# Gated tanh recurrence multiplied by a routed mixture-of-experts layer, plus residual

A Trainium2 kernel in raw Bass, and a series of changes to it. Each change is traced through the code, then its result is given.

The kernel walks the sequence in blocks of 32 scan steps. `run_bodies` gives every compute engine the same structure: the steps of one block, interleaved by slot number with projection, feed-forward and output work of the block and its neighbours. In the scan, VectorE multiplies the state by `ps_A` into `ps_z`, and ScalarE writes the tanh into the ring `h`. TensorE sums the ring into `ps_y`, while GpSimd, VectorE and ScalarE also serve the other work. The eight PSUM banks are fixed: `bank[0]` and `bank[1]` take numbered fills alternately, counted by `bank_filled` and `bank_drained`, and `ps_acc` has `acc_filled` and `acc_drained`. All order between engines comes from explicit semaphores, and the sync engine issues the loads and stores.

## The inputs

The reference program's inputs, by name, type and shape:

~~~text
L0_attn_x: float32 [4, 4096, 512]
L0_attn_w_in: float32 [1024, 512]
L0_attn_b_in: float32 [1024]
L0_attn_A: float32 [512, 64]
L0_attn_Bm: float32 [512, 64]
L0_attn_Cm: float32 [512, 64]
L0_attn_Dv: float32 [512]
L0_attn_w_out: float32 [512, 512]
L0_attn_b_out: float32 [512]
L0_attn_g_norm: float32 [512]
L0_ffn_W_enc: float32 [512, 1024]
L0_ffn_b_enc: float32 [1024]
L0_ffn_W_s2c: float32 [1024, 64]
L0_ffn_b_s2c: float32 [64]
L0_ffn_Wr: float32 [64, 8]
L0_ffn_br: float32 [8]
L0_ffn_W1: float32 [8, 64, 512]
L0_ffn_b1: float32 [8, 512]
L0_ffn_W2: float32 [8, 512, 64]
L0_ffn_b2: float32 [8, 64]
L0_ffn_W_c2s: float32 [64, 1024]
L0_ffn_b_c2s: float32 [1024]
L0_ffn_W_dec: float32 [1024, 512]
L0_ffn_b_dec: float32 [512]
L0_ffn_ln_g: float32 [512]
L0_ffn_ln_b: float32 [512]
~~~

## The kernel

This version passes the check below. Parts that the changes do not touch are left out, as marked.

~~~python
from contextlib import ExitStack
import numpy as np
import concourse.bass as bass
from concourse import mybir
F32 = mybir.dt.float32
ALU = mybir.AluOpType
ACT = mybir.ActivationFunctionType
AX = mybir.AxisListType
P = 128
B = 4
D = 512
S = 64
SP = 32
F = S // SP
STEPS = 32
QUAD = 4
NQ = STEPS // QUAD
CK = 4
RING = 8
KD = D // P
H = 1024
KH = H // P
M = 64
MA = M + 1
E = 8
EH = 512
T2 = 2 * P
NFILL = 34
LN_EPS = 1e-5
RMS_EPS = 1e-6
FILL_ENC, FILL_FIN, FILL_XT, FILL_WIN, FILL_CONTE, FILL_W1, FILL_C2S, FILL_DEC = 0, 4, 6, 8, 10, 14, 30, 33
SP_CHUNK = (-10, 0, 9, 10, 12, 12, 12, 12)
SP_X = -31
SP_STORE_SCRATCH = -17
SP_RESIDUAL = (36, 48)
SP_STORE_OUT = 55
POOL_PROJ_SCALE = -25
POOL_GATE_MUL = -3
POOL_DEC_SCALE = (32, 35)
POOL_DEC_SILU = (38, 40)
POOL_FIN_SKIP = 31
POOL_FIN_GATE = 36
POOL_FIN_ADD = (53, 59)
ACT_PROJ_NORM = -24.5
ACT_PROJ_EVAC = (-24.5, -23.5)
ACT_GATE_SIG = -4
ACT_SPIKES = (0.5, 2.5, 3.5, 4.5)
ACT_CONTT_COPY = 5.5
ACT_LOGITS_COPY = 6.5
ACT_ROUTE_SIG = 9.5
ACT_SCALE_CONT = (9.5, 10.5)
ACT_CONTET_COPY = (11.5, 11.5, 12.5, 12.5)
ACT_GATET_COPY = 12.5
ACT_RELU = (13.5, 13.5, 14.5, 14.5, 15.5, 15.5, 16.5, 16.5, 17.5, 17.5, 18.5, 19.5, 20, 20.5, 21.5, 21.5)
ACT_EO_COPY = 22.5
ACT_SPIKES_AGAIN = (23.5, 24.5, 25.5, 25.5)
ACT_DEC_SIG = (35.5, 39)
ACT_FIN_EVAC = 38
PE_Y = (5, 15, 18, 22, 29, 32, 34, 36)
PE_PROJ_TRANSPOSE = (-22, -21)
PE_PROJ_IN = (-20, -18)
PE_ENCODE = (2, 4, 4, 4)
PE_CONTROLLER = 6
PE_ROUTER = 8
PE_CONTET = (17, 17, 18, 18)
PE_GATET = 18
PE_EXPERTS = (19, 19, 19, 19, 19, 20, 22, 24, 28)
PE_TO_SPIKES = (31, 31, 31, 31)
PE_DECODE = (33, 33)
PE_FIN_TRANSPOSE = 39
PE_FIN_OUT = 41
DVE_PROJ_STATS = -25.5
DVE_PROJ_EVAC = (-21.25, -20.25)
DVE_ROUTE = (7.25, 7.5, 7.75, 7.75, 8, 8.25, 9, 9.75)
DVE_ROUTE_GATE = 10
DVE_DEC_STATS = (28.75, 31.75)
DVE_DEC_CENTRE = (30.75, 36.75)
DVE_DEC_NORM = (32.75, 37.75)
DVE_FIN_Y = 34.75
DVE_FIN_MUL = 40.5
DVE_PROJ_AGGR = -25.5
DVE_DEC_AGGR = (29.75, 33.75)
def build(nc, x, w_inT, b_in, A_T, B_T, Cm, Dv, w_outT, b_out, g_norm, W_enc, b_enc, W_s2c, b_s2c,
          Wr, br, W1, b1, W2, b2, W_c2s, b_c2s, W_dec, b_dec, ln_g, ln_b, out):
    NB = x.shape[1] // (2 * STEPS)
    LAST = NB - 1
    LT = NB * STEPS
    x_rows = x.rearrange("b (i m j q) d -> i j m b (q d)", m=NQ, j=QUAD, q=2)
    out_rows = out.rearrange("b (i m j q) d -> i j m b (q d)", m=NQ, j=QUAD, q=2)
    scratch = nc.dram_tensor("x_proj_scratch", (B, LT, D), F32, kind="Internal").ap()
    scratch_rows = scratch.rearrange("b (i m j) d -> i j m b d", m=NQ, j=QUAD)
    scratch_chunk = scratch.rearrange("b (i c t) d -> i c b (t d)", c=STEPS // CK, t=CK)
    with ExitStack() as ctx:
        def sb(name, shape):
            return ctx.enter_context(nc.sbuf_tensor(name, shape, F32))
        def pb(name, shape):
            return ctx.enter_context(nc.psum_tensor(name, shape, F32))
        def sem(name):
            return ctx.enter_context(nc.semaphore(name))
        w_in = sb("w_in", [P, KD, 2 * D])
        w_out = sb("w_out", [P, KD, D])
        w_enc = sb("w_enc", [P, KD, H])
        w_s2c = sb("w_s2c", [P, KH, M])
        w_r = sb("w_r", [P, E + M])
        w_1 = sb("w_1", [P, E, EH])
        w_2 = sb("w_2", [P, E * EH // P, M])
        w_c2s = sb("w_c2s", [P, H])
        w_dec = sb("w_dec", [P, KH, D])
        bt = sb("bt", [P, F, D])
        bias_rows = sb("bias_rows", [P, D])
        ones = sb("ones", [P, P])
        b_in_all = sb("b_in_all", [P, 2 * D])
        ln_g_all = sb("ln_g_all", [P, D])
        ln_b_all = sb("ln_b_all", [P, D])
        dv_all = sb("dv_all", [P, D])
        b_enc_col = sb("b_enc_col", [P, KH])
        b_c2s_col = sb("b_c2s_col", [P, KH])
        g_col = sb("g_col", [P, KD])
        cont_bias = sb("cont_bias", [P, 1])
        ident = sb("ident", [P, P])
        before = sb("before", [P, E, E])
        c_wide = sb("c_wide", [P, F, 2 * SP - 4])
# ... lines 123 to 130 left out
        xres = sb("xres", [P, D])
        xnT = sb("xnT", [P, 2, KD, 2, P])
        xp = sb("xp", [P, 2, D])
        gt = sb("gt", [P, 2, D])
        wide = sb("wide", [P, KH, T2])
        conte = sb("conte", [P, 2, E, MA])
        hT = sb("hT", [P, 2, 2 * T2])
# ... lines 138 to 151 left out
        d_r = sb("d_r", [P, 2])
        eoT = hT[:, 0, 0:T2]
        contT = hT[:, 1, 0:T2]
        gateT = w_1[96:96 + E, 0, 0:T2]
# ... lines 156 to 159 left out
        o = conte_flat[:, 0:D]
        oT = conte_flat[:, D:2 * D].rearrange("p (k t) -> p k t", k=KD)
        hidden = [hT[:, 0, :], hT[:, 1, :], conte_flat[:, 0:2 * T2], conte_flat[:, 2 * T2:4 * T2]]
        ps_A = pb("ps_A", [P, F, D])
        ps_z = pb("ps_z", [P, F, D])
        ps_y = pb("ps_y", [P, D])
        bank = [pb("bank0", [P, D]), pb("bank1", [P, D])]
        ps_acc = pb("ps_acc", [P, D])
        eo_acc = ps_acc[:, 0:T2]
# ... lines 169 to 185 left out
        acc_filled = sem("acc_filled")
        acc_drained = sem("acc_drained")
        u_ready = sem("u_ready")
        m_done = sem("m_done")
# ... lines 190 to 203 left out
        contT_ready = sem("contT_ready")
        contT_copied = sem("contT_copied")
        gateT_ready = sem("gateT_ready")
        gateT_copied = sem("gateT_copied")
        logits_ready = sem("logits_ready")
        logits_copied = sem("logits_copied")
        route_steps = sem("route_steps")
        weight_ready = sem("weight_ready")
        gate_ready = sem("gate_ready")
        conte_ready = sem("conte_ready")
        eo_ready = sem("eo_ready")
        eo_copied = sem("eo_copied")
        d_stats_done = sem("d_stats_done")
        d_scale_steps = sem("d_scale_steps")
        d_centred = sem("d_centred")
        g_sigmoid = sem("g_sigmoid")
        t1_ready = sem("t1_ready")
        o_ready = sem("o_ready")
        g_times_s = sem("g_times_s")
        tile_ready = sem("tile_ready")
        residual_loaded = sem("residual_loaded")
        n_loads = [0]
        def fill_number(blk, k):
            if isinstance(blk, int) and blk == 0:
                return 4 + k - (2 if k >= FILL_XT else 0)
            if isinstance(blk, int) and blk == LAST:
                return NFILL * blk + 2 + k - (4 if k >= FILL_CONTE else 0)
            return NFILL * blk + 2 + k
        def fill_count(n_or_blk, k):
            if isinstance(n_or_blk, int):
                return fill_number(n_or_blk, k) // 2 + 1
            return (NFILL // 2) * n_or_blk + (2 + k) // 2 + 1
        def proj_fill(blk, k):
            if isinstance(blk, int) and blk == 0:
                return None, (k - FILL_XT if k < FILL_WIN else 2 + k - FILL_WIN)
            return blk - 1, k
        def fin_fill(blk, k):
            if isinstance(blk, int) and blk == LAST:
                return None, NFILL * (LAST + 1) - 2 + k - FILL_FIN
            return blk + 1, k
        def count_of(at):
            body, k = at
            return k // 2 + 1 if body is None else fill_count(body, k)
        def wait_filled(eng, at):
            eng.wait_ge(bank_filled[at[1] % 2], count_of(at))
        def wait_drained(eng, at):
            eng.wait_ge(bank_drained[at[1] % 2], count_of(at))
        def wait_free(eng, at):
            if at[0] is None and at[1] < 2:
                return
            eng.wait_ge(bank_drained[at[1] % 2], count_of(at) - 1)
        def filled(ins, at):
            ins.then_inc(bank_filled[at[1] % 2], 1)
        def drained(ins, at):
            ins.then_inc(bank_drained[at[1] % 2], 1)
        dec_out = [bank[1], ps_acc]
        def wait_dec_filled(eng, blk, q):
            if q == 0:
                wait_filled(eng, (blk, FILL_DEC))
            else:
                eng.wait_ge(acc_filled, 2 * blk + 2)
        def wait_dec_drained(eng, blk, q):
            if q == 0:
                wait_drained(eng, (blk, FILL_DEC))
            else:
                eng.wait_ge(acc_drained, 2 * blk + 2)
        C2S_FILL = [FILL_C2S, FILL_C2S + 1, None, FILL_C2S + 2]
        def sg_number(blk, tile):
            if tile is None:
                return 0 if isinstance(blk, int) and blk == 0 else 3 * blk - 2
            if isinstance(blk, int) and blk == LAST:
                return 3 * blk + 1 + tile
            return 3 * blk + 2 + tile
        block = ctx.enter_context(nc.Block())
        def run_bodies(eng, steps, between, parts=1):
            def body(blk, par):
                for n in range(STEPS * parts):
                    slot = n / parts
                    steps(blk, slot)
                    if not is_first(blk):
                        between(blk - 1, 1 - par, slot + STEPS)
                    between(blk, par, slot)
                    if not is_last(blk):
                        between(blk + 1, 1 - par, slot - STEPS)
            body(0, 0)
            with eng.Fori(0, (LAST - 1) // 2) as pair:
                body(2 * pair + 1, 1)
                body(2 * pair + 2, 0)
            body(LAST, LAST % 2)
            for n in range(STEPS * parts):
                between(LAST, LAST % 2, STEPS + n / parts)
        def is_first(blk):
            return isinstance(blk, int) and blk == 0
        def is_last(blk):
            return isinstance(blk, int) and blk == LAST
        @block.sync
        def _(sp):
            def load(dst, src):
                sp.dma_start(dst, src).then_inc(weights_loaded, 16)
                n_loads[0] += 1
            def load_x(blk):
                if not is_first(blk):
                    for q in range(2):
                        wait_drained(sp, proj_fill(0 if isinstance(blk, int) and blk == 1 else blk - 1, FILL_XT + q))
                for j in range(QUAD):
                    sp.dma_start(xbuf[32 * j:32 * j + 32, :, :].rearrange("p q d -> p (q d)"),
                                 x_rows[blk, j]).then_inc(x_loaded, 16)
            def load_residual(blk, q):
                if not (is_first(blk) and q == 0):
                    sp.wait_ge(tile_ready, 1 + 2 * blk + q)
                for j in range(QUAD):
                    sp.dma_start(xres[32 * j:32 * j + 32, :],
                                 x_rows[blk, j][:, :, D * q:D * q + D]).then_inc(residual_loaded, 16)
            def store_scratch(blk, par):
                wait_drained(sp, proj_fill(blk, FILL_WIN))
                for j in range(QUAD):
                    sp.dma_start(scratch_rows[blk, j], xp[32 * j:32 * j + 32, par, :]
                                 ).then_inc(scratch_stored, 16)
            def load_chunk(blk, c):
                if not (is_first(blk) and c < 2):
                    sp.wait_ge(u_ready, STEPS * blk + CK * (c - 1))
                if c == 0:
                    sp.wait_ge(scratch_stored, 16 * QUAD * (blk + 1))
                for b in range(B):
                    sp.dma_start(xb[SP * b:SP * b + SP, c % 2, :, :].rearrange("p t d -> p (t d)"),
                                 scratch_chunk[blk, c, b].partition_broadcast(SP)
                                 ).then_inc(chunk_loaded[c % 2], 16)
            def store_out(blk):
                sp.wait_ge(tile_ready, 1 + 2 * blk + 2)
                for j in range(QUAD):
                    sp.dma_start(out_rows[blk, j],
                                 g[32 * j:32 * j + 32, :, :].rearrange("p q d -> p (q d)")
                                 ).then_inc(out_stored, 16)
            load_x(0)
            load(g_col[:, :], g_norm)
            load(w_in[:, :, :], w_inT.rearrange("(k p) n -> p k n", p=P))
            load(b_in_all[:, :], b_in.partition_broadcast(P))
            for b in range(B):
                load(h[SP * b:SP * b + SP, 0, :, :], A_T.rearrange("(f s) d -> s f d", f=F))
                load(bt[SP * b:SP * b + SP, :, :], B_T.rearrange("(f s) d -> s f d", f=F))
            load(h[:, 1, 0, 0:KD * S].rearrange("p (k s) -> p k s", k=KD), Cm.rearrange("(k p) s -> p k s", p=P))
            load(w_enc[:, :, :], W_enc.rearrange("(k p) n -> p k n", p=P))
            load(b_enc_col[:, :], b_enc)
            load(w_s2c[:, :, :], W_s2c.rearrange("(k p) n -> p k n", p=P))
            load(bias_rows[0:1, :], b_dec.partition_broadcast(1))
            load(bias_rows[32:33, :], b_out.partition_broadcast(1))
            for q in range(2):
                load(br_row[:, (E + M) * q:(E + M) * q + E], br.partition_broadcast(1))
            load(cont_bias[0:M, :], b_s2c)
            for half in range(2):
                load(w_r[M * half:M * half + M, 0:E], Wr)
            load(w_1[0:M, :, :], W1.rearrange("e m h -> m e h"))
            load(w_1[M:MA, :, :].rearrange("p e h -> p (e h)"), b1.rearrange("e h -> (e h)").partition_broadcast(1))
            load(w_2[:, :, :], W2.rearrange("e (t p) m -> p (e t) m", p=P))
            load(bias_2, b2)
            for half in range(2):
                load(w_c2s[M * half:M * half + M, :], W_c2s)
            load(b_c2s_col[:, :], b_c2s)
            load(w_dec[:, :, :], W_dec.rearrange("(k p) n -> p k n", p=P))
            load(w_out[:, :, :], w_outT.rearrange("(k p) n -> p k n", p=P))
            load(ln_g_all[:, :], ln_g.partition_broadcast(P))
            load(ln_b_all[:, :], ln_b.partition_broadcast(P))
            load(dv_all[:, :], Dv.partition_broadcast(P))
            store_scratch(0, 0)
            load_chunk(0, 0)
            def between(blk, par, slot):
                for c in range(STEPS // CK):
                    if slot == SP_CHUNK[c]:
                        load_chunk(blk, c)
                if slot == SP_X:
                    load_x(blk)
                if slot == SP_STORE_SCRATCH:
                    store_scratch(blk, par)
                for q in range(2):
                    if slot == SP_RESIDUAL[q]:
                        load_residual(blk, q)
                if slot == SP_STORE_OUT:
                    store_out(blk)
# ... lines 382 to 384 left out
        ALL_LOADED = 16 * n_loads[0]
        @block.gpsimd
        def _(pool):
# ... lines 388 to 398 left out
            def step(blk, slot):
                tau = int(slot)
                c = tau // CK
                if tau % CK == 0:
                    pool.wait_ge(chunk_loaded[c % 2], 16 * B * (4 * blk + c // 2 + 1))
                if not (is_first(blk) and tau < 2):
                    pool.wait_ge(z_ready, 2 * STEPS * blk + 2 * tau - 2)
                xt = xb[:, c % 2, tau % CK, :].unsqueeze(1).to_broadcast([P, F, D])
# ... lines 407 to 409 left out
                def link(ins):
                    ins.then_inc(p_scale_steps, 1)
                    n[0] += 1
                def wait_link():
                    pool.wait_ge(p_scale_steps, 8 * blk + n[0])
# ... lines 415 to 429 left out
            def gate_mul(blk, par):
                pool.wait_ge(gate_sigmoid, blk + 1)
                pool.tensor_tensor(gt[:, par, :], gt[:, par, :], sg[:, :], ALU.mult).then_inc(sg_used, 1)
# ... lines 433 to 439 left out
            def dec_silu(blk, q):
                pool.wait_ge(g_sigmoid, 2 * blk + q + 1)
                pool.tensor_tensor(g[:, q, :], g[:, q, :], sg[:, :], ALU.mult).then_inc(sg_used, 1)
            def fin_skip(blk, par):
                pool.wait_ge(eo_ready, blk + 1)
                pool.tensor_tensor(o, xp[:, par, :], dv_all[:, :], ALU.mult).then_inc(t1_ready, 1)
            def fin_gate(blk, par):
                pool.wait_ge(y_taken, blk + 1)
                pool.tensor_tensor(o, o, gt[:, par, :], ALU.mult).then_inc(o_ready, 1)
            def fin_add(blk, q):
                if q == 0:
                    pool.wait_ge(g_times_s, blk + 1)
                else:
                    wait_drained(pool, fin_fill(blk, FILL_FIN + 1))
                pool.wait_ge(residual_loaded, 16 * QUAD * (2 * blk + q + 1))
                pool.tensor_tensor(g[:, q, :], g[:, q, :], xres[:, :], ALU.add).then_inc(tile_ready, 1)
# ... lines 456 to 458 left out
            def between(blk, par, slot):
                if slot == POOL_PROJ_SCALE:
                    proj_scale(blk)
                if slot == POOL_GATE_MUL:
                    gate_mul(blk, par)
                for q in range(2):
                    if slot == POOL_DEC_SCALE[q]:
                        dec_scale(blk, q)
                    if slot == POOL_DEC_SILU[q]:
                        dec_silu(blk, q)
                if slot == POOL_FIN_SKIP:
                    fin_skip(blk, par)
                if slot == POOL_FIN_GATE:
                    fin_gate(blk, par)
                for q in range(2):
                    if slot == POOL_FIN_ADD[q]:
                        fin_add(blk, q)
            run_bodies(pool, step, between)
        @block.scalar
        def _(act):
            def tanh(blk, slot):
                tau = int(slot)
                f = int(F * (slot - tau))
                act.wait_ge(z_ready, 2 * STEPS * blk + 2 * tau + f + 1)
                if f == 0 and tau % QUAD == 0 and not (is_first(blk) and tau < RING):
                    act.wait_ge(y_done, NQ * blk + tau // QUAD - 1)
                act.activation(h[:, tau % RING, f, :], ps_z[:, f, :], ACT.Tanh).then_inc(h_ready, 1)
            def proj_norm(blk):
                act.wait_ge(p_scale_steps, 8 * blk + 8)
                for q in range(2):
                    act.activation(xbuf[:, q, :], xbuf[:, q, :], ACT.Identity, bias=p_nm[:, q:q + 1],
                                   scale=p_r[:, q:q + 1]).then_inc(p_normed, 1)
            def proj_evac(blk, par, q):
                at = proj_fill(blk, FILL_XT + q)
                wait_filled(act, at)
                drained(act.activation(xnT[:, par, :, q, :],
                                       bank[q][:, :].rearrange("p (k t) -> p k t", k=KD), ACT.Copy), at)
            def gate_sig(blk, par):
                wait_drained(act, proj_fill(blk, FILL_WIN + 1))
                if not is_first(blk):
                    act.wait_ge(sg_used, sg_number(blk, None))
                act.activation(sg[:, :], gt[:, par, :], ACT.Sigmoid).then_inc(gate_sigmoid, 1)
# ... lines 501 to 506 left out
            def spikes(blk, k):
                at = (blk, FILL_ENC + k)
                wait_filled(act, at)
                drained(sigmoids(bank[k % 2], k, b_enc_col), at)
            def spikes_again(blk, k):
                if C2S_FILL[k] is None:
                    act.wait_ge(acc_filled, 2 * blk + 1)
                    sigmoids(ps_acc, k, b_c2s_col).then_inc(acc_drained, 1)
                else:
                    at = (blk, C2S_FILL[k])
                    wait_filled(act, at)
                    drained(sigmoids(bank[at[1] % 2], k, b_c2s_col), at)
            def contT_copy(blk):
                act.wait_ge(contT_ready, blk + 1)
                act.activation(contT, contT_acc, ACT.Identity, bias=cont_bias[:, :]).then_inc(contT_copied, 1)
            def logits_copy(blk):
                act.wait_ge(logits_ready, blk + 1)
                act.activation(logit[:, :, :], logit_acc, ACT.Copy).then_inc(logits_copied, 1)
            def route_sig(blk):
                act.wait_ge(route_steps, 8 * blk + 8)
                act.activation(weight, margin, ACT.Sigmoid).then_inc(weight_ready, 1)
            def scale_cont(blk, q):
                if q == 0:
                    act.wait_ge(gate_ready, blk + 1)
                    if not is_first(blk):
                        wait_filled(act, fin_fill(blk - 1, FILL_FIN + 1))
                act.activation(conte[:, q, :, M], gate[:, q, :], ACT.Copy)
                for e in range(E):
                    ins = act.activation(conte[:, q, e, 0:M], cont_acc[:, q, :], ACT.Copy,
                                         scale=gate[:, q, e:e + 1])
                ins.then_inc(conte_ready, 1)
            def gateT_copy(blk):
                act.wait_ge(gateT_ready, blk + 1)
                act.activation(gateT, gateT_acc, ACT.Copy).then_inc(gateT_copied, 1)
            def conteT_copy(blk, k):
                at = (blk, FILL_CONTE + k)
                wait_filled(act, at)
                drained(act.activation(conteT[:, 2 * k:2 * k + 2, :],
                                       bank[k % 2][0:MA, :].rearrange("p (e t) -> p e t", e=2), ACT.Copy), at)
            def relu(blk, n):
                at = (blk, FILL_W1 + n)
                wait_filled(act, at)
                drained(act.activation(hidden[n % 4], bank[n % 2][:, :], ACT.Relu), at)
            def eo_copy(blk):
                act.wait_ge(eo_ready, blk + 1)
                act.activation(eoT, eo_acc, ACT.Copy).then_inc(eo_copied, 1)
            def dec_sig(blk, q):
                wait_dec_drained(act, blk, q)
                act.wait_ge(sg_used, sg_number(blk, q))
                act.activation(sg[:, :], g[:, q, :], ACT.Sigmoid).then_inc(g_sigmoid, 1)
            def fin_evac(blk):
                at = fin_fill(blk, FILL_FIN)
                wait_filled(act, at)
                drained(act.activation(oT, bank[0][:, :].rearrange("p (k t) -> p k t", k=KD), ACT.Copy), at)
            act.wait_ge(weights_loaded, ALL_LOADED)
            act.wait_ge(pool_made, 8)
            for half in range(2):
                rows = slice(M * half, M * half + M)
                act.activation(w_r[rows, E:E + M], ident[rows, rows], ACT.Copy)
            act.activation(ps_A[:, 0, :], h[:, 0, 0, :], ACT.Copy)
            act.activation(ps_A[:, 1, :], h[:, 0, 1, :], ACT.Copy).then_inc(ready, 1)
            proj_norm(0)
            proj_evac(0, 0, 0)
            proj_evac(0, 0, 1)
            gate_sig(0, 0)
            def between(blk, par, slot):
                if slot == ACT_PROJ_NORM:
                    proj_norm(blk)
                for q in range(2):
                    if slot == ACT_PROJ_EVAC[q]:
                        proj_evac(blk, par, q)
                if slot == ACT_GATE_SIG:
                    gate_sig(blk, par)
                for k in range(4):
                    if slot == ACT_SPIKES[k]:
                        spikes(blk, k)
                if slot == ACT_CONTT_COPY:
                    contT_copy(blk)
                if slot == ACT_LOGITS_COPY:
                    logits_copy(blk)
                if slot == ACT_ROUTE_SIG:
                    route_sig(blk)
                for q in range(2):
                    if slot == ACT_SCALE_CONT[q]:
                        scale_cont(blk, q)
                for k in range(4):
                    if slot == ACT_CONTET_COPY[k]:
                        conteT_copy(blk, k)
                if slot == ACT_GATET_COPY:
                    gateT_copy(blk)
                for n in range(16):
                    if slot == ACT_RELU[n]:
                        relu(blk, n)
                if slot == ACT_EO_COPY:
                    eo_copy(blk)
                for k in range(4):
                    if slot == ACT_SPIKES_AGAIN[k]:
                        spikes_again(blk, k)
                for q in range(2):
                    if slot == ACT_DEC_SIG[q]:
                        dec_sig(blk, q)
                if slot == ACT_FIN_EVAC:
                    fin_evac(blk)
            run_bodies(act, tanh, between, parts=F)
        @block.tensor
        def _(pe):
            def y(blk, k):
                pe.wait_ge(h_ready, 2 * STEPS * blk + 2 * QUAD * (k + 1))
                if k == 0 and not is_first(blk):
                    pe.wait_ge(y_taken, blk)
                for f in range(F):
                    for j in range(QUAD):
                        ins = pe.matmul(ps_y[32 * j:32 * j + 32, :],
                                        c_wide[:, f, SP - 4 - 4 * k:2 * SP - 4 - 4 * k],
                                        h[:, (QUAD * k + j) % RING, f, :],
                                        start=(k == 0 and f == 0), stop=(k == NQ - 1 and f == F - 1))
                ins.then_inc(y_done, 1)
            def proj_transpose(blk, q):
                at = proj_fill(blk, FILL_XT + q)
                pe.wait_ge(p_normed, 2 * blk + q + 1)
                wait_free(pe, at)
                for k in range(KD):
                    ins = pe.transpose(bank[q][:, P * k:P * k + P], xbuf[:, q, P * k:P * k + P], ident[:, :])
                filled(ins, at)
            def proj_in(blk, par, half):
                at = proj_fill(blk, FILL_WIN + half)
                wait_drained(pe, proj_fill(blk, FILL_XT))
                wait_free(pe, at)
                for k in range(KD):
                    ins = pe.matmul(bank[half][:, :], xnT[:, par, k, 0, :], w_in[:, k, D * half:D * half + D],
                                    start=(k == 0), stop=(k == KD - 1))
                filled(ins, at)
            def encode(blk, par, n):
                at = (blk, FILL_ENC + n)
                if n == 0:
                    wait_drained(pe, proj_fill(blk, FILL_XT))
                    wait_drained(pe, proj_fill(blk, FILL_XT + 1))
                wait_free(pe, at)
                for half in range(2):
                    m = 2 * n + half
                    for k in range(KD):
                        ins = pe.matmul(bank[n % 2][:, T2 * half:T2 * half + T2], w_enc[:, k, P * m:P * m + P],
                                        xnT[:, par, k, :, :], start=(k == 0), stop=(k == KD - 1))
                filled(ins, at)
            def controller(blk):
                wait_drained(pe, (blk, FILL_ENC + 2))
                wait_drained(pe, (blk, FILL_ENC + 3))
                if not is_first(blk):
                    wait_dec_drained(pe, blk - 1, 1)
                pe.matmul(ps_acc[:, T2:T2 + 2 * (E + M)], ones[96:97, :], br_row, start=True, stop=True)
                for k in range(KH):
                    half = k % 2
                    ins = pe.matmul(contT_acc[M * half:M * half + M, :], w_s2c[:, k, :], wide[:, k, :],
                                    start=False, stop=(k >= KH - 2), skip_group_check=True)
                ins.then_inc(contT_ready, 1)
            def router(blk):
                pe.wait_ge(contT_copied, blk + 1)
                for q in range(2):
                    tokens = contT[:, P * q:P * q + P]
                    ins = pe.matmul(routed[:, q, :], tokens, w_r[:, :], start=False, stop=True,
                                    skip_group_check=True)
                ins.then_inc(logits_ready, 1)
            def gateT_transpose(blk):
                pe.wait_ge(conte_ready, 2 * blk + 2)
                for q in range(2):
                    ins = pe.transpose(gateT_acc[:, P * q:P * q + P], gate[:, q, :], ident[:, :])
                ins.then_inc(gateT_ready, 1)
            def conteT_transpose(blk, n):
# ... lines 675 to 677 left out
                for e in range(2):
                    for q in range(2):
                        c0 = T2 * e + P * q
                        ins = pe.transpose(bank[n % 2][0:MA, c0:c0 + P], conte[:, q, 2 * n + e, :], ident[:, :])
                filled(ins, at)
            def expert_up(blk, n):
# ... lines 684 to 688 left out
                for half in range(2):
                    t = 2 * (n % 2) + half
                    ins = pe.matmul(bank[n % 2][:, T2 * half:T2 * half + T2], w_1[0:MA, e, P * t:P * t + P],
                                    conteT[:, e, :], start=True, stop=True)
                filled(ins, at)
            def expert_down(blk, n):
                if n == 0:
                    pe.wait_ge(gateT_copied, blk + 1)
                    pe.matmul(eo_acc[0:M, :], bias_2, gateT, start=True, stop=False)
                wait_drained(pe, (blk, FILL_W1 + n))
                for half in range(2):
                    t = 2 * (n % 2) + half
                    ins = pe.matmul(eo_acc[M * half:M * half + M, :], w_2[:, 4 * (n // 2) + t, :],
                                    hidden[n % 4][:, T2 * half:T2 * half + T2],
                                    start=(n == 0 and half == 1), stop=(n == 15))
                if n == 15:
                    ins.then_inc(eo_ready, 1)
# ... lines 706 to 710 left out
                    expert_down(blk, 2 * p - 2)
                    expert_down(blk, 2 * p - 1)
            def to_spikes(blk, n):
                if n == 0:
                    pe.wait_ge(eo_copied, blk + 1)
                at = None if C2S_FILL[n] is None else (blk, C2S_FILL[n])
                if at:
                    wait_free(pe, at)
                dst = bank[at[1] % 2] if at else ps_acc
                for half in range(2):
                    m = 2 * n + half
                    ins = pe.matmul(dst[:, T2 * half:T2 * half + T2], w_c2s[:, P * m:P * m + P],
                                    eoT, start=True, stop=True)
                if at:
                    filled(ins, at)
                else:
                    ins.then_inc(acc_filled, 1)
            def decode(blk, q):
                if q == 0:
                    wait_free(pe, (blk, FILL_DEC))
                else:
                    pe.wait_ge(acc_drained, 2 * blk + 1)
                dst = dec_out[q]
                pe.matmul(dst[:, :], ones[0:1, :], bias_rows[0:1, :], start=True, stop=False)
                for k in range(KH):
                    if q == 0 and k % 2 == 0:
                        if C2S_FILL[k // 2] is None:
                            pe.wait_ge(acc_drained, 2 * blk + 1)
                        else:
                            wait_drained(pe, (blk, C2S_FILL[k // 2]))
                    ins = pe.matmul(dst[:, :], wide[:, k, P * q:P * q + P], w_dec[:, k, :],
                                    start=False, stop=(k == KH - 1))
                if q == 0:
                    filled(ins, (blk, FILL_DEC))
                else:
                    ins.then_inc(acc_filled, 1)
            def fin_transpose(blk):
                at = fin_fill(blk, FILL_FIN)
                pe.wait_ge(o_ready, blk + 1)
                wait_free(pe, at)
                for k in range(KD):
                    ins = pe.transpose(bank[0][:, P * k:P * k + P], o[:, P * k:P * k + P], ident[:, :])
                filled(ins, at)
            def fin_out(blk):
                at = fin_fill(blk, FILL_FIN + 1)
                wait_drained(pe, fin_fill(blk, FILL_FIN))
                wait_free(pe, at)
                pe.matmul(bank[1][:, :], ones[32:33, :], bias_rows[32:33, :], start=True, stop=False)
                for k in range(KD):
                    ins = pe.matmul(bank[1][:, :], oT[:, k, :], w_out[:, k, :], start=False, stop=(k == KD - 1))
                filled(ins, at)
            pe.wait_ge(weights_loaded, ALL_LOADED)
            pe.wait_ge(consts_made, 1)
            pe.wait_ge(pool_made, 8)
            cm = h[:, 1, 0, 0:KD * S].rearrange("p (k s) -> p k s", k=KD)
            for f in range(F):
                for b in range(B):
                    for k in range(KD):
                        ins = pe.matmul(ps_acc[SP * b:SP * b + SP, f:f + 1], cm[:, k, SP * f:SP * f + SP],
                                        ones[:, 0:1], start=(k == 0), stop=(k == KD - 1))
            ins.then_inc(c_summed, 1)
            proj_transpose(0, 0)
# ... lines 773 to 776 left out
            def between(blk, par, slot):
                for k in range(NQ):
                    if slot == PE_Y[k]:
                        y(blk, k)
                for q in range(2):
                    if slot == PE_PROJ_TRANSPOSE[q]:
                        proj_transpose(blk, q)
                for half in range(2):
                    if slot == PE_PROJ_IN[half]:
                        proj_in(blk, par, half)
                for n in range(4):
                    if slot == PE_ENCODE[n]:
                        encode(blk, par, n)
                if slot == PE_CONTROLLER:
                    controller(blk)
                if slot == PE_ROUTER:
                    router(blk)
                for n in range(4):
                    if slot == PE_CONTET[n]:
                        conteT_transpose(blk, n)
                if slot == PE_GATET:
                    gateT_transpose(blk)
                for n in range(9):
                    if slot == PE_EXPERTS[n]:
                        experts(blk, n)
                for n in range(4):
                    if slot == PE_TO_SPIKES[n]:
                        to_spikes(blk, n)
                for q in range(2):
                    if slot == PE_DECODE[q]:
                        decode(blk, q)
                if slot == PE_FIN_TRANSPOSE:
                    fin_transpose(blk)
                if slot == PE_FIN_OUT:
                    fin_out(blk)
            run_bodies(pe, lambda blk, slot: None, between)
        @block.vector
        def _(dve):
            def step(blk, slot):
# ... lines 816 to 819 left out
                if part < F:
                    if not (is_first(blk) and tau == 0):
                        dve.wait_ge(h_ready, t2 - 1 + f)
                    dve.tensor_tensor(ps_z[:, f, :], h[:, (tau - 1) % RING, f, :], ps_A[:, f, :],
                                      ALU.mult).then_inc(m_done, 1)
                else:
                    if f == 0:
                        dve.wait_ge(u_ready, STEPS * blk + tau + 1)
# ... lines 828 to 830 left out
            def proj_stats(blk):
                dve.wait_ge(x_loaded, 16 * QUAD * (blk + 1))
                for q in range(2):
                    dve.bn_stats(p_st[:, q, :], xbuf[:, q, :]).then_inc(p_stats_done, 1)
            def proj_aggr(blk):
                dve.wait_ge(p_stats_done, 4 * blk + 2)
                dve.sem_inc(stats_settled, 1)
                for q in range(2):
                    dve.bn_aggr(p_mv[:, q, :], p_st[:, q, :]).then_inc(p_stats_done, 1)
            def proj_evac(blk, par, half):
                at = proj_fill(blk, FILL_WIN + half)
                wait_filled(dve, at)
                dve.wait_ge(p_scale_steps, 8 * blk + 8)
                dst = (xp, gt)[half]
                drained(dve.scalar_tensor_tensor(out=dst[:, par, :], in0=bank[half][:, :], scalar=p_rr[:, 0:1],
                                                 in1=b_in_all[:, D * half:D * half + D],
                                                 op0=ALU.mult, op1=ALU.add), at)
# ... lines 848 to 850 left out
            def route(blk, n):
                if n == 0:
                    dve.wait_ge(logits_copied, blk + 1)
                    for q in range(2):
                        dve.tensor_tensor(atleast[:, q], others[:, q], own[:, q], ALU.is_ge)
                        ins = dve.tensor_tensor(over[:, q], others[:, q], own[:, q], ALU.is_gt)
                else:
                    dve.wait_ge(route_steps, 8 * blk + n)
                if n == 1:
# ... lines 860 to 875 left out
            def route_gate(blk):
                dve.wait_ge(weight_ready, blk + 1)
                dve.tensor_tensor(gate[:, :, :], weight, sel[:, :, :], ALU.mult).then_inc(gate_ready, 1)
            def dec_stats(blk, q):
                wait_dec_filled(dve, blk, q)
                dve.bn_stats(d_st[:, q, :], dec_out[q][:, :]).then_inc(d_stats_done, 1)
            def dec_aggr(blk, q):
                dve.wait_ge(d_stats_done, 2 * (2 * blk + q) + 1)
                dve.sem_inc(stats_settled, 1)
                dve.bn_aggr(d_mv[:, q, :], d_st[:, q, :]).then_inc(d_stats_done, 1)
            def dec_centre(blk, q):
                v = dec_out[q][:, :]
                dve.wait_ge(d_stats_done, 2 * (2 * blk + q) + 2)
                dve.scalar_tensor_tensor(out=v, in0=v, scalar=d_mv[:, q, 0:1], in1=ln_g_all[:, :],
                                         op0=ALU.subtract, op1=ALU.mult).then_inc(d_centred, 1)
            def dec_norm(blk, q):
# ... lines 892 to 900 left out
                else:
                    ins.then_inc(acc_drained, 1)
            def fin_y(blk):
                dve.wait_ge(t1_ready, blk + 1)
                dve.wait_ge(y_done, NQ * (blk + 1))
                dve.tensor_tensor(o, ps_y[:, :], o, ALU.add).then_inc(y_taken, 1)
            def fin_mul(blk):
                at = fin_fill(blk, FILL_FIN + 1)
                wait_filled(dve, at)
                dve.wait_ge(sg_used, sg_number(blk, 1) + 1)
                dve.tensor_tensor(g[:, 0, :], bank[1][:, :], g[:, 0, :], ALU.mult).then_inc(g_times_s, 1)
                drained(dve.tensor_tensor(g[:, 1, :], bank[1][:, :], g[:, 1, :], ALU.mult), at)
            dve.sem_inc(tile_ready, 1)
# ... lines 914 to 935 left out
            def between(blk, par, slot):
                if slot == DVE_PROJ_STATS:
                    proj_stats(blk)
                if slot == DVE_PROJ_AGGR:
                    proj_aggr(blk)
                for half in range(2):
                    if slot == DVE_PROJ_EVAC[half]:
                        proj_evac(blk, par, half)
                for n in range(8):
                    if slot == DVE_ROUTE[n]:
                        route(blk, n)
                if slot == DVE_ROUTE_GATE:
                    route_gate(blk)
                for q in range(2):
                    if slot == DVE_DEC_STATS[q]:
                        dec_stats(blk, q)
                    if slot == DVE_DEC_AGGR[q]:
                        dec_aggr(blk, q)
                    if slot == DVE_DEC_CENTRE[q]:
                        dec_centre(blk, q)
                    if slot == DVE_DEC_NORM[q]:
                        dec_norm(blk, q)
                if slot == DVE_FIN_Y:
                    fin_y(blk)
                if slot == DVE_FIN_MUL:
                    fin_mul(blk)
            run_bodies(dve, step, between, parts=2 * F)
_PRE = "L0_attn_"
_FFN = "L0_ffn_"
_ORDER = [_PRE + n for n in ("x", "w_in", "b_in", "A", "Bm", "Cm", "Dv", "w_out", "b_out", "g_norm")] + \
         [_FFN + n for n in ("W_enc", "b_enc", "W_s2c", "b_s2c", "Wr", "br", "W1", "b1", "W2", "b2",
                             "W_c2s", "b_c2s", "W_dec", "b_dec", "ln_g", "ln_b")]
_TRANSPOSED = {_PRE + "w_in", _PRE + "A", _PRE + "Bm", _PRE + "w_out"}
_COLUMNS = {_PRE + "g_norm", _FFN + "b_enc", _FFN + "b_c2s", _FFN + "b_s2c"}
def lay_out(name, a):
    if name in _TRANSPOSED:
        a = a.T
    if name in _COLUMNS:
        a = a.reshape(-1, min(P, a.size)).T
    return np.ascontiguousarray(a)
def kernel(**inputs):
# ... lines 977 to 980 left out
    for name in _ORDER:
        a = lay_out(name, np.asarray(inputs[name]))
        arrays[f"in_{name}"] = a
        args.append(nc.dram_tensor(f"in_{name}", a.shape, mybir.dt.from_np(a.dtype), kind="ExternalInput").ap())
    out = nc.dram_tensor("out_0", inputs[_ORDER[0]].shape, F32, kind="ExternalOutput").ap()
# ... lines 986 to 989 left out
~~~

## The check

Each version is built for the chip and then run in the instruction-level simulator with its race detector on. The run must end, and the outputs must be finite and agree with the reference within bounds. A version can fail by a data race (a PSUM bank conflict among them), a semaphore race, a deadlock, NaN or inf, wrong values, a read of memory that it has not written, or a refusal by the build. The simulator fills memory that was never written with NaN and refuses most reads of bytes that still belong to an earlier tile.

## Change 1, to the kernel above

~~~diff
--- before.py
+++ after.py
@@ -720,7 +720,7 @@
                 for half in range(2):
                     m = 2 * n + half
                     ins = pe.matmul(dst[:, T2 * half:T2 * half + T2], w_c2s[:, P * m:P * m + P],
-                                    eoT, start=True, stop=True)
+                                    eoT, start=(half == 0), stop=True, skip_group_check=True)
                 if at:
                     filled(ins, at)
                 else:
~~~

In `to_spikes`, only the `half == 0` matmul now carries `start=True`; the second half is issued with `start=False` and `skip_group_check=True`. Two things are to be checked: whether the first half's `start` clears the written-bits under columns `T2:2 * T2` of `dst`, so that the second half overwrites there, and whether every later group in `bank[0]`, `bank[1]` and `ps_acc` is independent of the bits left set.

`dst` holds 512 fp32 columns, one 2 KiB bank, and `T2` is 256. Each `w_c2s[:, P * m:P * m + P]` has 128 columns, so both matmuls write all four quadrants. Half 0 is issued first; the Trainium skill's PSUM page says that a `first_mm` matmul clears the bits of its whole bank over the quadrants it writes. It then sets columns 0:256 only. Half 1 comes next, finds 256:512 clear, and overwrites. `spikes_again` waits for the increment on half 1, so it reads both halves complete.

Afterwards all 512 columns are set. In `bank[0]`, fill 30 is followed by fill 32, whose half 0 starts, and fill 32 by the next block's `encode`, which starts both halves. `bank[1]` passes to `decode` q = 0 and `ps_acc` to q = 1; each opens with the 512-column `bias_rows[0:1, :]` matmul under `start=True`. In block `LAST`, `fin_transpose` follows fill 32, which already left columns 256:512, those of its k = 2 and 3, set in the passing kernel. No later group depends on the extra set bits.

Verdict: it passes the check.

Result: the version passed the check.

## Change 2, on top of change 1

~~~diff
--- before.py
+++ after.py
@@ -56,6 +56,8 @@
 ACT_SPIKES_AGAIN = (23.5, 24.5, 25.5, 25.5)
 ACT_DEC_SIG = (35.5, 39)
 ACT_FIN_EVAC = 38
+ACT_OUT_SEED = 37
+ACT_DEC_SEED = (25, 26)
 PE_Y = (5, 15, 18, 22, 29, 32, 34, 36)
 PE_PROJ_TRANSPOSE = (-22, -21)
 PE_PROJ_IN = (-20, -18)
@@ -107,7 +109,8 @@
         w_c2s = sb("w_c2s", [P, H])
         w_dec = sb("w_dec", [P, KH, D])
         bt = sb("bt", [P, F, D])
-        bias_rows = sb("bias_rows", [P, D])
+        b_dec_all = sb("b_dec_all", [P, D])
+        b_out_all = sb("b_out_all", [P, D])
         ones = sb("ones", [P, P])
         b_in_all = sb("b_in_all", [P, 2 * D])
         ln_g_all = sb("ln_g_all", [P, D])
@@ -213,6 +216,8 @@
         conte_ready = sem("conte_ready")
         eo_ready = sem("eo_ready")
         eo_copied = sem("eo_copied")
+        dec_seeded = sem("dec_seeded")
+        out_seeded = sem("out_seeded")
         d_stats_done = sem("d_stats_done")
         d_scale_steps = sem("d_scale_steps")
         d_centred = sem("d_centred")
@@ -286,9 +291,8 @@
                     if not is_last(blk):
                         between(blk + 1, 1 - par, slot - STEPS)
             body(0, 0)
-            with eng.Fori(0, (LAST - 1) // 2) as pair:
-                body(2 * pair + 1, 1)
-                body(2 * pair + 2, 0)
+            for blk in range(1, LAST):
+                body(blk, blk % 2)
             body(LAST, LAST % 2)
             for n in range(STEPS * parts):
                 between(LAST, LAST % 2, STEPS + n / parts)
@@ -345,8 +349,8 @@
             load(w_enc[:, :, :], W_enc.rearrange("(k p) n -> p k n", p=P))
             load(b_enc_col[:, :], b_enc)
             load(w_s2c[:, :, :], W_s2c.rearrange("(k p) n -> p k n", p=P))
-            load(bias_rows[0:1, :], b_dec.partition_broadcast(1))
-            load(bias_rows[32:33, :], b_out.partition_broadcast(1))
+            load(b_dec_all[:, :], b_dec.partition_broadcast(P))
+            load(b_out_all[:, :], b_out.partition_broadcast(P))
             for q in range(2):
                 load(br_row[:, (E + M) * q:(E + M) * q + E], br.partition_broadcast(1))
             load(cont_bias[0:M, :], b_s2c)
@@ -550,6 +554,15 @@
             def eo_copy(blk):
                 act.wait_ge(eo_ready, blk + 1)
                 act.activation(eoT, eo_acc, ACT.Copy).then_inc(eo_copied, 1)
+            def dec_seed(blk, q):
+                if q == 0:
+                    wait_drained(act, (blk, C2S_FILL[1]))
+                else:
+                    act.wait_ge(acc_drained, 2 * blk + 1)
+                act.activation(dec_out[q][:, :], b_dec_all[:, :], ACT.Copy).then_inc(dec_seeded, 1)
+            def out_seed(blk):
+                wait_free(act, fin_fill(blk, FILL_FIN + 1))
+                act.activation(bank[1][:, :], b_out_all[:, :], ACT.Copy).then_inc(out_seeded, 1)
             def dec_sig(blk, q):
                 wait_dec_drained(act, blk, q)
                 act.wait_ge(sg_used, sg_number(blk, q))
@@ -603,8 +616,13 @@
                     if slot == ACT_SPIKES_AGAIN[k]:
                         spikes_again(blk, k)
                 for q in range(2):
+                    if slot == ACT_DEC_SEED[q]:
+                        dec_seed(blk, q)
+                for q in range(2):
                     if slot == ACT_DEC_SIG[q]:
                         dec_sig(blk, q)
+                if slot == ACT_OUT_SEED:
+                    out_seed(blk)
                 if slot == ACT_FIN_EVAC:
                     fin_evac(blk)
             run_bodies(act, tanh, between, parts=F)
@@ -646,7 +664,8 @@
                     m = 2 * n + half
                     for k in range(KD):
                         ins = pe.matmul(bank[n % 2][:, T2 * half:T2 * half + T2], w_enc[:, k, P * m:P * m + P],
-                                        xnT[:, par, k, :, :], start=(k == 0), stop=(k == KD - 1))
+                                        xnT[:, par, k, :, :], start=(k == 0 and half == 0), stop=(k == KD - 1),
+                                        skip_group_check=True)
                 filled(ins, at)
             def controller(blk):
                 wait_drained(pe, (blk, FILL_ENC + 2))
@@ -726,12 +745,8 @@
                 else:
                     ins.then_inc(acc_filled, 1)
             def decode(blk, q):
-                if q == 0:
-                    wait_free(pe, (blk, FILL_DEC))
-                else:
-                    pe.wait_ge(acc_drained, 2 * blk + 1)
+                pe.wait_ge(dec_seeded, 2 * blk + q + 1)
                 dst = dec_out[q]
-                pe.matmul(dst[:, :], ones[0:1, :], bias_rows[0:1, :], start=True, stop=False)
                 for k in range(KH):
                     if q == 0 and k % 2 == 0:
                         if C2S_FILL[k // 2] is None:
@@ -739,7 +754,7 @@
                         else:
                             wait_drained(pe, (blk, C2S_FILL[k // 2]))
                     ins = pe.matmul(dst[:, :], wide[:, k, P * q:P * q + P], w_dec[:, k, :],
-                                    start=False, stop=(k == KH - 1))
+                                    start=False, stop=(k == KH - 1), skip_group_check=True)
                 if q == 0:
                     filled(ins, (blk, FILL_DEC))
                 else:
@@ -754,10 +769,10 @@
             def fin_out(blk):
                 at = fin_fill(blk, FILL_FIN + 1)
                 wait_drained(pe, fin_fill(blk, FILL_FIN))
-                wait_free(pe, at)
-                pe.matmul(bank[1][:, :], ones[32:33, :], bias_rows[32:33, :], start=True, stop=False)
+                pe.wait_ge(out_seeded, blk + 1)
                 for k in range(KD):
-                    ins = pe.matmul(bank[1][:, :], oT[:, k, :], w_out[:, k, :], start=False, stop=(k == KD - 1))
+                    ins = pe.matmul(bank[1][:, :], oT[:, k, :], w_out[:, k, :], start=False, stop=(k == KD - 1),
+                                    skip_group_check=True)
                 filled(ins, at)
             pe.wait_ge(weights_loaded, ALL_LOADED)
             pe.wait_ge(consts_made, 1)
~~~

The bias matmuls of `decode` and `fin_out` give way to ScalarE seed copies counted by `dec_seeded` and `out_seeded`, `encode` starts once per fill, and the block loop is unrolled. Two things are to be checked: whether every written-bit of `bank[1]` and `ps_acc` is set when the unstarted matmuls reach a seed, and whether `dec_seed` and `out_seed` write only after the bank's last reader and before its next matmul.

Before `decode` q = 0, `bank[1]` was last written by `to_spikes` n = 1: half 0 starts and sets columns 0:256, half 1 sets 256:512 unstarted. `ps_acc` gets the same from n = 2. Before `fin_out`, `bank[1]` was last written by `encode` n = 3, which starts once and sets all 512 columns, or in `LAST` by `decode` q = 0, which also sets 512. All matmuls cover 128 partitions. The Trainium skill's PSUM page says that ScalarE writes leave the bits alone, so every unstarted matmul adds to the seed.

`dec_seed` q = 0 waits for fill 31's drain, made by `spikes_again(blk, 1)`; q = 1 waits for `acc_drained` at 2·blk + 1, made by `spikes_again(blk, 2)`. `decode` waits for `dec_seeded` at 2·blk + q + 1. `out_seed` waits for `bank_drained[1]` at 17·blk + 20, the drain of fill 34·blk + 39 by `spikes(blk + 1, 3)`. That call stands at slot 36.5, ahead of 37. In `LAST` it waits for `decode` q = 0's drain, which `dec_sig` at 35.5 already awaited. `fin_out` waits for `out_seeded`. Every seed falls between reader and matmul.

Verdict: it passes the check.

Result: the version passed the check.

## Change 3, on top of change 1

~~~diff
--- before.py
+++ after.py
@@ -646,7 +646,8 @@
                     m = 2 * n + half
                     for k in range(KD):
                         ins = pe.matmul(bank[n % 2][:, T2 * half:T2 * half + T2], w_enc[:, k, P * m:P * m + P],
-                                        xnT[:, par, k, :, :], start=(k == 0), stop=(k == KD - 1))
+                                        xnT[:, par, k, :, :], start=(k == 0 and half == 0), stop=(k == KD - 1),
+                                        skip_group_check=True)
                 filled(ins, at)
             def controller(blk):
                 wait_drained(pe, (blk, FILL_ENC + 2))
~~~

In `encode`, `start=True` is now given only on the `k == 0` matmul of the first half, and `skip_group_check=True` is added. Two things are to be checked: whether the second half's `k == 0` matmul finds the written-bits of `T2:2 * T2` clear and so overwrites the bank's old data, and whether the second half's later matmuls accumulate without disturbing the first half's sums before `spikes` reads them.

`bank[n % 2]` is 512 fp32 columns, one 2 KiB bank, and each `w_enc[:, k, P * m:P * m + P]` has 128 columns, so every matmul writes all four quadrants. For half 0, k = 0 carries `start=True`; by the Trainium skill's PSUM page it clears the bits of the entire bank and sets those of columns 0:256. Half 0's k = 1 to 3 touch only 0:256. Half 1's k = 0 therefore finds 256:512 clear and replaces the bank's old data with its own product.

Half 1's k = 1 to 3 find those bits set and add, in columns 256:512 only, so half 0's sums are untouched. `filled(ins, at)` sits on half 1's k = 3 matmul. The skill's TensorE page says that matmuls complete in program order, so `spikes`, which calls `wait_filled`, reads eight finished products. The next fills do not need clear bits: n = 2 and 3 start again, and `fin_out` starts over 512 columns. `fin_transpose` follows n = 2, and in block 0 `proj_transpose` follows n = 2 and n = 3; n = 2 and n = 3 already left columns 256:512, those of k = 2 and 3, set in the version it starts from.

Verdict: it passes the check.

Result: the version passed the check.
